# Start-up synchronization of the Pool engine in a two-layer attention and mixture-of-experts kernel in raw per-engine blocks

A Trainium2 kernel in raw Bass, reviewed for correctness before it was run.

## The reference

~~~python
import numpy as np
import jax
import jax.numpy as jnp
def _softmax(x, axis=-1):
    return jax.nn.softmax(x, axis=axis)
def _gelu(x):
    return jax.nn.gelu(x, approximate=True)
def _silu(x):
    return jax.nn.silu(x)
def _sigmoid(x):
    return jax.nn.sigmoid(x)
def _layernorm(x, axis=-1, eps=1e-05):
    m = jnp.mean(x, axis=axis, keepdims=True)
    v = jnp.var(x, axis=axis, keepdims=True)
    return (x - m) / jnp.sqrt(v + eps)
def _scatter_add(tgt, idx, src, axis=0):
    return tgt.at[idx].add(src)
def _segment_sum(src, seg, n):
    return jax.ops.segment_sum(src, seg, n)
kernel_name = 'mk_prb_d2_jaxref_r8_e9495f'
def setup_inputs(seed: int=0):
    np.random.seed(seed)
    _w = jnp.asarray
    def _L0_attn_setup():
        import jax, jax.numpy as jnp
        import numpy as np
        D = 128
        H = 16
        HD = D // H
        EPS = 1e-06
        def _rmsnorm(x, w):
            xf = x.astype(jnp.float32)
            var = jnp.mean(xf * xf, axis=-1, keepdims=True)
            return (w * (xf * jax.lax.rsqrt(var + EPS))).astype(x.dtype)
        key = jax.random.key(seed)
        ks = jax.random.split(key, 10)
        B, N = (2, 256)
        s = 0.02
        return {'x': jax.random.normal(ks[0], (B, N, D), jnp.float32), 'Wq': jax.random.normal(ks[1], (D, D + H), jnp.float32) * s, 'bq': jnp.zeros((D + H,), jnp.float32), 'Wk': jax.random.normal(ks[2], (D, D), jnp.float32) * s, 'bk': jnp.zeros((D,), jnp.float32), 'Wv': jax.random.normal(ks[3], (D, D), jnp.float32) * s, 'bv': jnp.zeros((D,), jnp.float32), 'Wo': jax.random.normal(ks[4], (D, D), jnp.float32) * s, 'bo': jnp.zeros((D,), jnp.float32), 'qn_w': jnp.ones((HD,), jnp.float32), 'kn_w': jnp.ones((HD,), jnp.float32)}
    _L0_attn_in = _L0_attn_setup()
    def _L0_ffn_setup():
        import jax, jax.numpy as jnp
        import numpy as np
        B, S, D = (2, 256, 128)
        E, K, F = (16, 2, 64)
        FS = 128
        key = jax.random.key(seed)
        ks = jax.random.split(key, 8)
        def w(k, shape, fan_in):
            return jax.random.normal(k, shape, jnp.float32) / np.sqrt(fan_in).astype(np.float32)
        return {'x': jax.random.normal(ks[0], (B, S, D), jnp.float32), 'Wr': w(ks[1], (D, E), D), 'Wg': w(ks[2], (E, D, F), D), 'Wu': w(ks[3], (E, D, F), D), 'Wd': w(ks[4], (E, F, D), F), 'Sg': w(ks[5], (D, FS), D), 'Su': w(ks[6], (D, FS), D), 'Sd': w(ks[7], (FS, D), FS)}
    _L0_ffn_in = _L0_ffn_setup()
    def _L1_attn_setup():
        import jax, jax.numpy as jnp
        import numpy as np
        NUM_HEADS = 16
        key = jax.random.key(seed)
        kx, kq, kk, kv = jax.random.split(key, 4)
        N, S, D = (2, 512, 128)
        scale = 1.0 / np.sqrt(D)
        x = jax.random.normal(kx, (N, S, D), dtype=jnp.float32)
        Wq = jax.random.normal(kq, (D, D), dtype=jnp.float32) * scale
        Wk = jax.random.normal(kk, (D, D), dtype=jnp.float32) * scale
        Wv = jax.random.normal(kv, (D, D), dtype=jnp.float32) * scale
        return {'x': x, 'Wq': Wq, 'Wk': Wk, 'Wv': Wv}
    _L1_attn_in = _L1_attn_setup()
    def _L1_ffn_setup():
        import jax, jax.numpy as jnp
        import numpy as np
        E = 8
        TOPK = 2
        def _moe_forward(x, Wg, W1, W2, W3):
            B, S, D = x.shape
            xt = x.reshape(-1, D)
            T = xt.shape[0]
            logits = xt @ Wg.T
            scores = jax.nn.softmax(logits, axis=-1)
            w, idx = jax.lax.top_k(scores, TOPK)
            w = w / (w.sum(axis=-1, keepdims=True) + 1e-20)
            cw = jnp.zeros((T, E), xt.dtype).at[jnp.arange(T)[:, None], idx].add(w)
            h = jax.nn.silu(jnp.einsum('td,ehd->teh', xt, W1)) * jnp.einsum('td,ehd->teh', xt, W3)
            out = jnp.einsum('teh,edh->ted', h, W2)
            y = jnp.einsum('te,ted->td', cw, out)
            return y.reshape(B, S, D)
        key = jax.random.key(seed)
        k0, k1, k2, k3, k4 = jax.random.split(key, 5)
        B, S, D, H = (1, 256, 128, 352)
        scale = 0.02
        x = jax.random.normal(k0, (B, S, D), jnp.float32)
        Wg = jax.random.normal(k1, (E, D), jnp.float32) * scale
        W1 = jax.random.normal(k2, (E, H, D), jnp.float32) * scale
        W2 = jax.random.normal(k3, (E, D, H), jnp.float32) * scale
        W3 = jax.random.normal(k4, (E, H, D), jnp.float32) * scale
        return {'x': x, 'Wg': Wg, 'W1': W1, 'W2': W2, 'W3': W3}
    _L1_ffn_in = _L1_ffn_setup()
    _d = {'L0_attn_x': _L0_attn_in['x'], 'L0_attn_Wq': _L0_attn_in['Wq'], 'L0_attn_bq': _L0_attn_in['bq'], 'L0_attn_Wk': _L0_attn_in['Wk'], 'L0_attn_bk': _L0_attn_in['bk'], 'L0_attn_Wv': _L0_attn_in['Wv'], 'L0_attn_bv': _L0_attn_in['bv'], 'L0_attn_Wo': _L0_attn_in['Wo'], 'L0_attn_bo': _L0_attn_in['bo'], 'L0_attn_qn_w': _L0_attn_in['qn_w'], 'L0_attn_kn_w': _L0_attn_in['kn_w'], 'L0_ffn_Wr': _L0_ffn_in['Wr'], 'L0_ffn_Wg': _L0_ffn_in['Wg'], 'L0_ffn_Wu': _L0_ffn_in['Wu'], 'L0_ffn_Wd': _L0_ffn_in['Wd'], 'L0_ffn_Sg': _L0_ffn_in['Sg'], 'L0_ffn_Su': _L0_ffn_in['Su'], 'L0_ffn_Sd': _L0_ffn_in['Sd'], 'L1_attn_Wq': _L1_attn_in['Wq'], 'L1_attn_Wk': _L1_attn_in['Wk'], 'L1_attn_Wv': _L1_attn_in['Wv'], 'L1_ffn_Wg': _L1_ffn_in['Wg'], 'L1_ffn_W1': _L1_ffn_in['W1'], 'L1_ffn_W2': _L1_ffn_in['W2'], 'L1_ffn_W3': _L1_ffn_in['W3']}
    _x0 = _d['L0_attn_x']
    _d['L0_attn_x'] = jax.random.normal(jax.random.fold_in(jax.random.key(seed), 1), (4, 512, 128), dtype=_x0.dtype)
    del _x0
    return _d
def reference(L0_attn_x, L0_attn_Wq, L0_attn_bq, L0_attn_Wk, L0_attn_bk, L0_attn_Wv, L0_attn_bv, L0_attn_Wo, L0_attn_bo, L0_attn_qn_w, L0_attn_kn_w, L0_ffn_Wr, L0_ffn_Wg, L0_ffn_Wu, L0_ffn_Wd, L0_ffn_Sg, L0_ffn_Su, L0_ffn_Sd, L1_attn_Wq, L1_attn_Wk, L1_attn_Wv, L1_ffn_Wg, L1_ffn_W1, L1_ffn_W2, L1_ffn_W3):
    def _L0_attn_ref(x, Wq, bq, Wk, bk, Wv, bv, Wo, bo, qn_w, kn_w):
        import jax, jax.numpy as jnp
        import numpy as np
        D = 128
        H = 16
        HD = D // H
        EPS = 1e-06
        def _rmsnorm(x, w):
            xf = x.astype(jnp.float32)
            var = jnp.mean(xf * xf, axis=-1, keepdims=True)
            return (w * (xf * jax.lax.rsqrt(var + EPS))).astype(x.dtype)
        B, N, _ = x.shape
        qg = x @ Wq + bq
        Q, gate = (qg[..., :D], qg[..., D:])
        K = x @ Wk + bk
        V = x @ Wv + bv
        Q = Q.reshape(B, N, H, HD).transpose(0, 2, 1, 3)
        K = K.reshape(B, N, H, HD).transpose(0, 2, 1, 3)
        V = V.reshape(B, N, H, HD).transpose(0, 2, 1, 3)
        Q = _rmsnorm(Q, qn_w)
        K = _rmsnorm(K, kn_w)
        scores = jnp.einsum('bhqd,bhkd->bhqk', Q, K) / jnp.sqrt(jnp.float32(HD))
        attn = jax.nn.softmax(scores.astype(jnp.float32), axis=-1).astype(Q.dtype)
        out = jnp.einsum('bhqk,bhkd->bhqd', attn, V)
        out = out.transpose(0, 2, 1, 3)
        out = out * jax.nn.sigmoid(gate)[..., None]
        out = out.reshape(B, N, D)
        return out @ Wo + bo
    def _L0_ffn_ref(x, Wr, Wg, Wu, Wd, Sg, Su, Sd):
        import jax, jax.numpy as jnp
        import numpy as np
        B, S, D = (2, 256, 128)
        E, K, F = (16, 2, 64)
        FS = 128
        b, s, d = x.shape
        T = b * s
        xf = x.reshape(T, d)
        shared = jax.nn.silu(xf @ Sg) * (xf @ Su) @ Sd
        probs = jax.nn.softmax(xf @ Wr, axis=-1)
        topk_p, topk_i = jax.lax.top_k(probs, K)
        n_exp = Wr.shape[1]
        cw = jnp.zeros((T, n_exp), x.dtype).at[jnp.arange(T)[:, None], topk_i].add(topk_p)
        def step(acc, ew):
            wg, wu, wd, c = ew
            y = jax.nn.silu(xf @ wg) * (xf @ wu) @ wd
            return (acc + y * c[:, None], None)
        routed, _ = jax.lax.scan(step, jnp.zeros_like(xf), (Wg, Wu, Wd, cw.T))
        return (routed + shared).reshape(b, s, d)
    def _L1_attn_ref(x, Wq, Wk, Wv):
        import jax, jax.numpy as jnp
        import numpy as np
        NUM_HEADS = 16
        N, S, D = x.shape
        H = NUM_HEADS
        hd = D // H
        q = (x @ Wq.T).reshape(N, S, H, hd).transpose(0, 2, 1, 3)
        k = (x @ Wk.T).reshape(N, S, H, hd).transpose(0, 2, 1, 3)
        v = (x @ Wv.T).reshape(N, S, H, hd).transpose(0, 2, 1, 3)
        energy = jnp.einsum('nhqd,nhkd->nhqk', q, k)
        attn = jax.nn.softmax(energy / jnp.sqrt(jnp.float32(hd)), axis=3)
        out = jnp.einsum('nhql,nhld->nhqd', attn, v)
        return out.transpose(0, 2, 1, 3).reshape(N, S, D)
    def _L1_ffn_ref(x, Wg, W1, W2, W3):
        import jax, jax.numpy as jnp
        import numpy as np
        E = 8
        TOPK = 2
        def _moe_forward(x, Wg, W1, W2, W3):
            B, S, D = x.shape
            xt = x.reshape(-1, D)
            T = xt.shape[0]
            logits = xt @ Wg.T
            scores = jax.nn.softmax(logits, axis=-1)
            w, idx = jax.lax.top_k(scores, TOPK)
            w = w / (w.sum(axis=-1, keepdims=True) + 1e-20)
            cw = jnp.zeros((T, E), xt.dtype).at[jnp.arange(T)[:, None], idx].add(w)
            h = jax.nn.silu(jnp.einsum('td,ehd->teh', xt, W1)) * jnp.einsum('td,ehd->teh', xt, W3)
            out = jnp.einsum('teh,edh->ted', h, W2)
            y = jnp.einsum('te,ted->td', cw, out)
            return y.reshape(B, S, D)
        return _moe_forward(x, Wg, W1, W2, W3)
    x = L0_attn_x
    xn = _layernorm(x, axis=-1)
    x = x + _L0_attn_ref(xn, L0_attn_Wq, L0_attn_bq, L0_attn_Wk, L0_attn_bk, L0_attn_Wv, L0_attn_bv, L0_attn_Wo, L0_attn_bo, L0_attn_qn_w, L0_attn_kn_w) + _L0_ffn_ref(xn, L0_ffn_Wr, L0_ffn_Wg, L0_ffn_Wu, L0_ffn_Wd, L0_ffn_Sg, L0_ffn_Su, L0_ffn_Sd)
    xn = _layernorm(x, axis=-1)
    x = x + _L1_attn_ref(xn, L1_attn_Wq, L1_attn_Wk, L1_attn_Wv) + _L1_ffn_ref(xn, L1_ffn_Wg, L1_ffn_W1, L1_ffn_W2, L1_ffn_W3)
    return x
_drawn_inputs = setup_inputs
def setup_inputs(seed=0):
    import zlib
    import numpy as np
    out = dict(_drawn_inputs(seed))
    spreads = {'L0_attn_bq': (0.0, 0.8),
     'L0_attn_bk': (0.0, 0.8),
     'L0_attn_bv': (0.0, 0.653),
     'L0_attn_bo': (0.0, 0.1),
     'L0_attn_qn_w': (1.0, 0.6),
     'L0_attn_kn_w': (1.0, 0.6)}
    factors = {'L0_attn_Wq': 8.0,
     'L0_attn_Wk': 8.0,
     'L0_attn_Wv': 8.0,
     'L0_attn_Wo': 5.08,
     'L1_ffn_Wg': 8.0,
     'L1_ffn_W1': 8.0,
     'L1_ffn_W2': 8.0,
     'L1_ffn_W3': 8.0,
     'L1_attn_Wq': 2.84,
     'L1_attn_Wk': 2.796}
    for name, (base, spread) in spreads.items():
        noise = np.random.default_rng([zlib.crc32(name.encode()), seed]).standard_normal(out[name].shape)
        drawn = base * np.exp(spread * noise) if base else spread * noise
        out[name] = jnp.asarray(drawn.astype(out[name].dtype))
    for name, factor in factors.items():
        out[name] = (out[name] * factor).astype(out[name].dtype)
    return out
~~~

## The kernel before

This version failed with a data race:

~~~text
RaceCondition: Serialization hazard (Pool instruction with Q7 core 0 writing SBUF partitions 64-79 then Pool instruction with Q7 core 4 writing SBUF partitions 64-79): the earlier instruction is Pool instruction #5 and engine Pool is only synchronized with Pool instructions through #4 when the current instruction issues; two Q7 cores both reading, or both writing, the same 16 SBUF partitions at the same time can corrupt data and hang the Pool engine (seen on trn2 hardware). Make the Pool engine wait for the earlier instruction's completion before it issues the current one.
Earlier instruction:
I-2443 :  PL Memset out=[dt.float32@k_stack_0_set+262144:[[4096, 32], [1, 4096]]] mode=Const constant=1065369472  update:S[ones_set_0]++1
Current instruction:
I-2456 :  PL TensorTensor wait:S[var_done_0]>=1 out=[dt.float32@rstd_0_set:[[4, 128], [1, 4]]] in=[dt.float32@var_eps_0_set:[[4, 128], [1, 4]], dt.float32@minus_half_0_set:[[1, 128], [0, 4]]] op=AluOpType.pow  update:S[rstd_done_0]++1
~~~

Parts that the change does not touch are left out, as marked.

~~~python
import concourse.bass as bass
from concourse import mybir
from contextlib import ExitStack
import struct
F32 = mybir.dt.float32
BF16 = mybir.dt.bfloat16
ACT = mybir.ActivationFunctionType
ALU = mybir.AluOpType
AXIS = mybir.AxisListType
B, N, D = 4, 512, 128
H, HD = 16, 8
P = 128
J = N // P
G, HG = 4, 4
VW = 32
STACK = 9 * HD
MAXROWS = 3
SLOTS = 3
BANK = 512
R = 3
LN_EPS = 1e-5
RMS_EPS = 1e-6
SCALE = float(HD) ** -0.5
TWO_ONES = struct.unpack("<f", b"\x80\x3f\x80\x3f")[0]
NOT_THERE = -1.0
TAKEN = -2.0
class Tally:
    def __init__(self, nc, ctx, name, per, credit=0):
        self.sem = ctx.enter_context(nc.semaphore(name))
# ... lines 30 to 34 left out
def stages(layer, main, setup):
    C = layer["chunks"]
# ... lines 37 to 119 left out
FILLS = {"XT", "QK", "VG", "MS", "CW", "BC", "GU", "M", "NT", "E", "AT", "OT", "YT"}
def layer_block(nc, layer, x_all, hbm):
    n, E, C = layer["n"], layer["E"], layer["chunks"]
    VGW = layer["vgw"]
# ... lines 124 to 127 left out
    with ExitStack() as ctx:
        def sb(name, shape, dt=F32):
            return ctx.enter_context(nc.sbuf_tensor(f"{name}_{n}", shape, dt))
# ... lines 131 to 197 left out
        slot = [ctx.enter_context(nc.psum_tensor(f"slot{s}_{n}", [P, 2 * BANK], F32)) for s in range(SLOTS)]
        pv_ps = ctx.enter_context(nc.psum_tensor(f"pv_ps_{n}", [P, BANK], F32))
        y_ps = ctx.enter_context(nc.psum_tensor(f"y_ps_{n}", [P, BANK], F32))
# ... lines 201 to 204 left out
        loaded = [ctx.enter_context(nc.semaphore(f"loaded{k}_{n}")) for k in range(4)]
        consts_set = ctx.enter_context(nc.semaphore(f"consts_set_{n}"))
        ones_set = ctx.enter_context(nc.semaphore(f"ones_set_{n}"))
        sel_set = ctx.enter_context(nc.semaphore(f"sel_set_{n}"))
        carried = ctx.enter_context(nc.semaphore(f"carried_{n}"))
# ... lines 210 to 261 left out
        def _(sp):
# ... lines 263 to 276 left out
            else:
                for part in range(3):
                    rows = min(P, 352 - part * P)
                    sp.dma_start(w_down[0:rows, part:C:3, :],
                                 hbm["down"][:, part * P:part * P + rows, :].rearrange("e f d -> f e d"))\
                      .then_inc(loaded[3], 16)
            sp.wait_ge(ones_set, 1)
            def turn(ph, i):
                for stage in ph.order:
# ... lines 286 to 523 left out
                        nc.scalar.activation(mxT[:, g, :], ps[:, 0:BANK].bitcast(BF16)[0:3 * HG, 0:N], ACT.Copy)\
                            .then_inc(slot_free, 1)
                    elif kind == "E":
                        g, j, half = stage[1:]
                        sc.wait_ge(filled(ph, stage), filled_at(ph, i, stage))
                        if half == 0:
                            sc.wait_ge(p_used.sem, p_used.at(i, g * J + j + 1 - J))
                        nc.scalar.activation(probsT[:, j, 2 * half:2 * half + 2, :],
                                             ps[:].rearrange("p (a t) -> p a t", a=2), ACT.Exp, scale=SCALE)\
                            .then_inc(slot_free, 1)
                    elif kind == "PO":
                        g = stage[1]
                        sc.wait_ge(p_used.sem, p_used.at(i, (g + 1) * J))
                        nc.scalar.activation(pv_sb[:, g % 2, :], pv_ps[:], ACT.Copy).then_inc(pv_out.sem, 1)
                    elif kind == "OT":
                        sc.wait_ge(filled(ph, stage), filled_at(ph, i, stage))
                        nc.scalar.activation(attT[:], ps[:, 0:N], ACT.Copy).then_inc(slot_free, 1)
                    elif kind == "YT":
                        if n == 0:
                            sc.wait_ge(y_full.sem, y_full.at(i, 1))
                            nc.scalar.activation(y_sb[:], y_ps[:], ACT.Identity, bias=cols[:, 4:5])\
                                .then_inc(y_out.sem, 1)
                        else:
                            sc.wait_ge(h_used.sem, h_used.at(i, C))
                            nc.scalar.activation(y_sb[:], y_ps[:], ACT.Copy).then_inc(y_out.sem, 1)
            turn(first, -1)
            with sc.Fori(0, B - 1, 1) as i:
                turn(body, i)
            turn(last, B - 1)
        @block.vector
        def _(ve):
            used = [0]
            def link(ph, i, ins, alone=False):
                used[0] += 1
                ins.then_inc(dve_chain.sem, 1)
                ve.wait_ge(dve_chain.sem, ph.link(i, "dve", used[0]))
                if alone:
                    carry(ve)
            nc.vector.memset(minus_half[:], -0.5).then_inc(consts_set, 1)
            nc.vector.memset(v[:], 1.0).then_inc(consts_set, 1)
            nc.vector.memset(probs[:], NOT_THERE).then_inc(consts_set, 1)
            nc.vector.memset(top2[:], NOT_THERE).then_inc(consts_set, 1)
            ve.wait_ge(loaded[0], 96 if n == 0 else 32)
            nc.vector.tensor_copy(ident_b[:], ident[:]).then_inc(sel_set, 1)
            ve.wait_ge(consts_set, 4)
            def turn(ph, i):
                used[0] = 0
                for stage in ph.order:
                    kind = stage[0]
                    if stage in ph.ring:
                        ps = slot[ph.slot(stage)]
                        slot_free = emptied(ph, stage)
                    if kind == "LN":
                        for j in range(J):
                            last = nc.vector.bn_stats(stats[:, j, :], x_all[:, bass.ds(i * J + (J + j), 1), :].rearrange("p a d -> p (a d)"))
                        link(ph, i, last, alone=True)
                        for j in range(J):
                            last = nc.vector.bn_aggr(mv[:, j, :], stats[:, j, :])
                        link(ph, i, last)
                        nc.vector.tensor_scalar(var_eps[:], mv[:, :, 1], LN_EPS, None, ALU.add).then_inc(var_done.sem, 1)
                    elif kind == "XN":
                        ve.wait_ge(rstd_done.sem, rstd_done.next(i, 1))
                        for j in range(J):
                            last = nc.vector.tensor_scalar(xn[:, j, :], x_all[:, bass.ds(i * J + (J + j), 1), :].rearrange("p a d -> p (a d)"),
                                                           mv[:, j, 0:1], rstd[:, j:j + 1], ALU.subtract, ALU.mult)
                        last.then_inc(ln_done.sem, 1)
                    elif kind == "VG":
                        ve.wait_ge(filled(ph, stage), filled_at(ph, i, stage))
                        both = ps[:].rearrange("p (a t) -> p a t", a=2)[:, :, 0:2 * VGW].rearrange("p a (b w) -> p a b w", b=2)
                        v4 = v_next[:].rearrange("p (a b) d -> p a b d", a=2)
                        if n == 0:
                            bv = bias_vg[:, 0:D].unsqueeze(1).unsqueeze(1).broadcast_to([P, 2, 2, D])
                            nc.vector.tensor_tensor(v4, both[:, :, :, 0:D], bv, ALU.add)
                            bg = bias_vg[:, D:D + H].unsqueeze(1).unsqueeze(1).broadcast_to([P, 2, 2, H])
                            nc.vector.tensor_tensor(gate[:].rearrange("p (a b) e -> p a b e", a=2), both[:, :, :, D:D + H],
                                                    bg, ALU.add).then_inc(gate_raw.sem, 1)
                        else:
                            nc.vector.tensor_copy(v4, both[:, :, :, 0:D])
                        nc.vector.tensor_copy(logits[:].rearrange("p (a b) e -> p a b e", a=2), both[:, :, :, VGW - E:VGW])\
                            .then_inc(slot_free, 1)
                    elif kind == "RC":
                        k = stage[1]
                        if k == 0:
                            ve.wait_ge(emptied(ph, ("MS",)), emptied_at(ph, i, ("MS",)))
                        quarter = rinv[:].rearrange("p a t -> p (a t)")[:, k * 256:(k + 1) * 256]
                        nc.vector.reciprocal(quarter, quarter).then_inc(rc_done.sem, 1)
                    elif kind == "QN":
                        ve.wait_ge(rc_done.sem, rc_done.next(i, 4))
                        for a in range(2):
                            nc.vector.scalar_tensor_tensor(out=qk[:, a, :], in0=qk_raw[:, a, :], scalar=cols[:, 2 + a:3 + a],
                                                           in1=rinv[:, a, :], op0=ALU.mult, op1=ALU.mult)\
                                .then_inc(qk_done.sem, 1)
                    elif kind == "HAND":
                        nc.vector.tensor_copy(xnT[:], xnT_next[:]).then_inc(hand_done.sem, 1)
                        ve.wait_ge(p_used.sem, p_used.next(i, 0))
                        ve.wait_ge(emptied(ph, ("VG",)), emptied_at(ph, i, ("VG",)))
                        nc.vector.tensor_copy(v[:, :, :, 0:HD], v_next[:].rearrange("p j (h d) -> p j h d", h=H))\
                            .then_inc(hand_v_done.sem, 1)
                        if n == 0:
                            ve.wait_ge(gate_tanh.sem, gate_tanh.next(i, 1))
                            link(ph, i, nc.vector.tensor_scalar(gate_sig[:], gate[:], 1.0, 0.5, ALU.add, ALU.mult))
                    elif kind == "RT":
                        ve.wait_ge(emptied(ph, ("VG",)), emptied_at(ph, i, ("VG",)))
                        link(ph, i, nc.vector.tensor_reduce(lmax[:], logits[:], AXIS.X, ALU.max))
                        nc.vector.tensor_tensor(logits[:], logits[:], lmax[:].unsqueeze(2).broadcast_to([P, J, E]),
                                                ALU.subtract).then_inc(logits_done.sem, 1)
                    elif kind == "RW":
                        p = probs[:, :, 0:E]
                        ve.wait_ge(exp_routed.sem, exp_routed.next(i, 1))
                        link(ph, i, nc.vector.tensor_reduce(psum_[:], p, AXIS.X, ALU.add))
                        link(ph, i, nc.vector.reciprocal(psum_[:], psum_[:]))
                        link(ph, i, nc.vector.tensor_tensor(p, p, psum_[:].unsqueeze(2).broadcast_to([P, J, E]), ALU.mult),
                             alone=True)
                        for j in range(J):
                            last = nc.vector.max(top8[:, j, :], probs[:, j, 0:E])
                        link(ph, i, last)
                        link(ph, i, nc.vector.tensor_copy(top2[:, :, 0:2], top8[:, :, 0:2]), alone=True)
                        for j in range(J):
                            last = nc.vector.match_replace(marked[:, j, :], top2[:, j, :], probs[:, j, :], TAKEN)
                        link(ph, i, last)
                        c_in = nc.vector.scalar_tensor_tensor(out=cw[:], in0=marked[:, :, 0:E], scalar=(NOT_THERE + TAKEN) / 2,
                                                              in1=p, op0=ALU.is_lt, op1=ALU.mult)
                        if n == 0:
                            c_in.then_inc(cw_done.sem, 1)
                        else:
                            link(ph, i, c_in)
                            link(ph, i, nc.vector.tensor_tensor(psum_[:], top8[:, :, 0], top8[:, :, 1], ALU.add))
                            link(ph, i, nc.vector.tensor_scalar(psum_[:], psum_[:], 1e-20, None, ALU.add))
                            link(ph, i, nc.vector.reciprocal(psum_[:], psum_[:]))
                            nc.vector.tensor_tensor(cw[:], cw[:], psum_[:].unsqueeze(2).broadcast_to([P, J, E]), ALU.mult)\
                                .then_inc(cw_done.sem, 1)
                    elif kind == "BC":
                        e = stage[1]
                        ve.wait_ge(filled(ph, stage), filled_at(ph, i, stage))
                        if n == 1:
                            if e == 0:
                                ve.wait_ge(hand_done.sem, hand_done.at(i, 1))
                            nc.vector.tensor_tensor(xe[:, e % 2, :], xnT[:], ps[:, 0:N], ALU.mult).then_inc(slot_free, 1)
                        else:
                            c = e + 1
                            ve.wait_ge(h_done.sem, h_done.at(i, c + 1 - R))
                            nc.vector.tensor_tensor(upc[:, c % R, :], up[:, c % R, :], ps[:, 0:N], ALU.mult)\
                                .then_inc(slot_free, 1)
                    elif kind == "GU":
                        c = stage[1]
                        rows = chunk_rows(c)
                        ve.wait_ge(actgu.sem, actgu.at(i, 2 * (c + 1)))
                        ve.wait_ge(h_done.sem, h_done.at(i, c + 1 - R))
                        ve.wait_ge(filled(ph, stage), filled_at(ph, i, stage))
                        nc.vector.scalar_tensor_tensor(out=act[0:rows, c % R, :], in0=th[0:rows, c % R, :], scalar=1.0,
                                                       in1=ps[0:rows, 0:N], op0=ALU.add, op1=ALU.mult)\
                            .then_inc(slot_free, 1)
                    elif kind == "M":
                        g, u = stage[1], stage[2]
                        hh, j0 = u // 2, 2 * (u % 2)
                        ve.wait_ge(filled(ph, stage), filled_at(ph, i, stage))
                        nc.vector.tensor_reduce(mx[:, g, hh, j0:j0 + 2], ps[:].rearrange("p (a t) -> p a t", a=2),
                                                AXIS.X, ALU.max).then_inc(slot_free, 1)
                    elif kind == "AT":
                        g = stage[1]
                        ve.wait_ge(filled(ph, stage), filled_at(ph, i, stage))
                        src = ps[:, 0:N].rearrange("p (j h c) -> p j h c", j=J, h=HG)
                        link(ph, i, nc.vector.reciprocal(inv[:], src[:, :, :, HD]))
                        use = inv
                        if n == 0:
                            link(ph, i, nc.vector.tensor_tensor(inv2[:], inv[:], gate_sig[:, :, g * HG:(g + 1) * HG], ALU.mult))
                            use = inv2
                        dst = att[:, :, g * HG * HD:(g + 1) * HG * HD].rearrange("p j (h d) -> p j h d", h=HG)
                        nc.vector.tensor_tensor(dst, src[:, :, :, 0:HD], use[:].unsqueeze(3).broadcast_to([P, J, HG, HD]),
                                                ALU.mult).then_inc(slot_free, 1)
                    elif kind == "YT":
                        ve.wait_ge(filled(ph, stage), filled_at(ph, i, stage))
                        xs = x_all[:, bass.ds(i * J, J), :]
                        y = ps[:, 0:N].rearrange("p (j d) -> p j d", j=J)
                        if n == 0:
                            nc.vector.tensor_tensor(xs, xs, y, ALU.add).then_inc(slot_free, 1)
                        else:
                            ve.wait_ge(out_dma.sem, out_dma.at(i, 0))
                            nc.vector.tensor_tensor(out_sb[:], xs, y, ALU.add).then_inc(slot_free, 1)
                            ve.wait_ge(emptied(ph, stage), emptied_at(ph, i, stage))
                            nc.vector.tensor_tensor(out_sb[:], out_sb[:], att[:], ALU.add).then_inc(out_done.sem, 1)
                assert used[0] == ph.links["dve"], (n, ph.main, ph.setup, used, ph.links)
            turn(first, -1)
            ve.wait_ge(loaded[1], 16)
            nc.vector.tensor_copy(select[:], select_f[:]).then_inc(sel_set, 1)
            with ve.Fori(0, B - 1, 1) as i:
                turn(body, i)
            turn(last, B - 1)
        @block.gpsimd
        def _(gp):
            used = [0]
            def link(ph, i, ins):
                used[0] += 1
                ins.then_inc(pool_chain.sem, 1)
                gp.wait_ge(pool_chain.sem, ph.link(i, "pool", used[0]))
                carry(gp)
            nc.gpsimd.memset(k_stack[64:96].rearrange("p h t -> p (h t)").bitcast(F32), TWO_ONES).then_inc(ones_set, 1)
            for t in (*free, parts_out, h_done, h_used, p_used, pv_out, y_out, out_dma):
                gp.sem_inc(t.sem, t.credit)
            gp.wait_ge(consts_set, 4)
            def turn(ph, i):
                used[0] = 0
                for stage in ph.order:
                    kind = stage[0]
                    if kind == "LN":
                        gp.wait_ge(var_done.sem, var_done.next(i, 1))
                        nc.gpsimd.tensor_tensor(rstd[:], var_eps[:], minus_half[:].broadcast_to([P, J]), ALU.pow)\
                            .then_inc(rstd_done.sem, 1)
                    elif kind == "SQ":
                        gp.wait_ge(qkraw_done.sem, qkraw_done.next(i, 1))
                        gp.wait_ge(emptied(ph, ("QK",)), emptied_at(ph, i, ("QK",)))
                        nc.gpsimd.tensor_tensor(squares[:], qk_raw[:], qk_raw[:], ALU.mult).then_inc(sq_done.sem, 1)
                    elif kind == "PT":
                        gp.wait_ge(hi_done.sem, hi_done.next(i, 1))
                        link(ph, i, nc.gpsimd.tensor_tensor(rest[:], qk[:], parts[:, :, 0], ALU.subtract))
                        link(ph, i, nc.gpsimd.tensor_tensor(parts[:, :, 1], qk[:], parts[:, :, 0], ALU.subtract))
                        nc.gpsimd.tensor_tensor(parts[:, :, 2], rest[:], parts[:, :, 1], ALU.subtract)\
                            .then_inc(parts_done.sem, 1)
                    elif kind == "RW":
                        gp.wait_ge(cw_done.sem, cw_done.next(i, 1))
                        carry(gp)
                        link(ph, i, nc.gpsimd.tensor_copy(cw_parts[:, :, 0, :], cw[:]))
                        link(ph, i, nc.gpsimd.tensor_tensor(cw_rest[:], cw[:], cw_parts[:, :, 0, :], ALU.subtract))
                        link(ph, i, nc.gpsimd.tensor_copy(cw_parts[:, :, 1, :], cw_rest[:]))
                        nc.gpsimd.tensor_tensor(cw_parts[:, :, 2, :], cw_rest[:], cw_parts[:, :, 1, :], ALU.subtract)\
                            .then_inc(cwp_done.sem, 1)
                    elif kind == "GU":
                        c = stage[1]
                        rows = chunk_rows(c)
                        if n == 1 or c == 0:
                            gp.wait_ge(emptied(ph, ("GU", c)), emptied_at(ph, i, ("GU", c)))
                            gp.wait_ge(h_used.sem, h_used.at(i, c + 1 - R))
                            nc.gpsimd.tensor_tensor(hid[0:rows, c % R, :], act[0:rows, c % R, :], up[0:rows, c % R, :],
                                                    ALU.mult).then_inc(h_done.sem, 1)
                    elif kind == "BC" and n == 0:
                        c = stage[1] + 1
                        gp.wait_ge(emptied(ph, ("GU", c)), emptied_at(ph, i, ("GU", c)))
                        gp.wait_ge(emptied(ph, stage), emptied_at(ph, i, stage))
                        gp.wait_ge(h_used.sem, h_used.at(i, c + 1 - R))
                        nc.gpsimd.tensor_tensor(hid[:, c % R, :], act[:, c % R, :], upc[:, c % R, :],
                                                ALU.mult).then_inc(h_done.sem, 1)
                    elif kind == "M" and stage[2] == 7:
                        g = stage[1]
                        for u in range(8):
                            if all(ph.slot(("M", g, w)) != ph.slot(("M", g, u)) for w in range(u + 1, 8)):
                                gp.wait_ge(emptied(ph, ("M", g, u)), emptied_at(ph, i, ("M", g, u)))
                        carry(gp)
                        hi, mid, lo = (mx_parts[:, g, :, a, :] for a in range(3))
                        link(ph, i, nc.gpsimd.tensor_scalar(mx_neg[:], mx[:, g].rearrange("p h j -> p j h"), -1.0, None, ALU.mult))
                        link(ph, i, nc.gpsimd.tensor_copy(hi, mx_neg[:]))
                        link(ph, i, nc.gpsimd.tensor_tensor(mx_rest[:], mx_neg[:], hi, ALU.subtract))
                        link(ph, i, nc.gpsimd.tensor_copy(mid, mx_rest[:]))
                        nc.gpsimd.tensor_tensor(lo, mx_rest[:], mid, ALU.subtract).then_inc(mxp_done.sem, 1)
                assert used[0] == ph.links["pool"], (n, ph.main, ph.setup, used, ph.links)
            turn(first, -1)
            with gp.Fori(0, B - 1, 1) as i:
                turn(body, i)
            turn(last, B - 1)
def layers():
    return (
        {"n": 0, "E": 16, "chunks": 9, "hidden": 9 * P, "vgw": D + H + 16, "att_cols": 2 * D + (D + H + 16) + D,
         "span": 4.2, "lag": 1.5, "values": 3.6,
         "links": {"dve": (10, 8), "pool": (9, 12)}},
        {"n": 1, "E": 8, "chunks": 24, "hidden": 8 * 352, "vgw": D + 8, "att_cols": 2 * D + (D + 8),
         "span": 4.4, "lag": 2.5, "values": 3.6,
         "links": {"dve": (13, 4), "pool": (9, 12)}},
    )
def two_layers(nc, h0, h1):
    with ExitStack() as ctx:
        x_all = ctx.enter_context(nc.sbuf_tensor("x_all", [P, B * J, D], F32))
        l0, l1 = layers()
        layer_block(nc, l0, x_all, h0)
        layer_block(nc, l1, x_all, h1)
def kernel(**inputs):
    import numpy as np
    import concourse.bacc as bacc
    from concourse.bass_utils import run_bass_kernel_spmd
    x = {k: np.asarray(a) for k, a in inputs.items()}
    by_d = np.arange(D).reshape(H, HD).T.reshape(D)
    per_d = np.repeat(np.arange(HD), H)
    f0, f1 = x["L0_ffn_Wg"], x["L1_ffn_W1"]
    def side(a):
        return np.transpose(a, (1, 0, 2)).reshape(D, -1)
    wq0 = x["L0_attn_Wq"]
    eye = np.eye(P, dtype=np.float32)
    sel0 = np.zeros((3, 16, 8, P), np.float32)
    sel1 = np.zeros((3, 8, 8, P), np.float32)
    for c in range(8):
        sel0[:, 2 * c, c, 0:64] = 1.0
        sel0[:, 2 * c + 1, c, 64:128] = 1.0
        sel1[:, c, c, :] = 1.0
    head_mean = (np.arange(P)[:, None] % H == np.arange(P)[None] % H).astype(np.float32) / HD
    arrays0 = {
        "x": x["L0_attn_x"].reshape(B * N, D),
        "ident": eye,
        "select": sel0.reshape(48, 8 * P),
        "head_mean": head_mean,
        "cols": np.stack([x["L0_attn_bq"][:D][by_d], x["L0_attn_bk"][by_d], x["L0_attn_qn_w"][per_d],
                          x["L0_attn_kn_w"][per_d], x["L0_attn_bo"], np.full(D, RMS_EPS, np.float32)], axis=1),
        "bias_vg": np.concatenate([x["L0_attn_bv"], x["L0_attn_bq"][D:]]),
        "att": np.concatenate([wq0[:, :D][:, by_d], x["L0_attn_Wk"][:, by_d], x["L0_attn_Wv"], wq0[:, D:],
                               x["L0_ffn_Wr"], x["L0_attn_Wo"]], axis=1),
        "gate": np.concatenate([x["L0_ffn_Sg"], side(x["L0_ffn_Wg"])], axis=1),
        "up": np.concatenate([x["L0_ffn_Su"], side(x["L0_ffn_Wu"])], axis=1),
        "down": np.concatenate([x["L0_ffn_Sd"][None], x["L0_ffn_Wd"].reshape(8, P, D)]).transpose(1, 0, 2),
    }
    arrays1 = {
        "ident": eye,
        "select": sel1.reshape(24, 8 * P),
        "att": np.concatenate([x["L1_attn_Wq"].T[:, by_d], x["L1_attn_Wk"].T[:, by_d], x["L1_attn_Wv"].T,
                               x["L1_ffn_Wg"].T], axis=1),
        "gate": side(np.transpose(x["L1_ffn_W1"], (0, 2, 1))),
        "up": side(np.transpose(x["L1_ffn_W3"], (0, 2, 1))),
        "down": np.transpose(x["L1_ffn_W2"], (0, 2, 1)),
    }
    nc = bacc.Bacc("TRN2", target_bir_lowering=False, num_devices=1)
    given, hbm = {}, []
    for n, arrays in enumerate((arrays0, arrays1)):
        aps = {}
        for name, a in arrays.items():
            a = np.ascontiguousarray(a)
            full = f"in{n}_{name}"
            given[full] = a
            aps[name] = nc.dram_tensor(full, a.shape, mybir.dt.from_np(a.dtype), kind="ExternalInput").ap()
        aps["parts"] = nc.dram_tensor(f"parts{n}", (B, 2, 3, P, N), BF16, kind="Internal").ap()
        aps["maxima"] = nc.dram_tensor(f"maxima{n}", (B, G, 3 * HG, N), BF16, kind="Internal").ap()
        hbm.append(aps)
    hbm[1]["out"] = nc.dram_tensor("out", (B, N, D), F32, kind="ExternalOutput").ap()
    two_layers(nc, hbm[0], hbm[1])
    r = run_bass_kernel_spmd(nc, [given], core_ids=[0])
    return r.results[0]["out"]
~~~

## The change

The kernel runs two transformer layers on five engines with hand-placed semaphores, and Pool takes the layer-norm power, squares, bf16 splits and part of the expert products. At the start of each layer Pool fills partitions 64 to 95 of `k_stack` with packed bf16 ones, grants the ring credits and waits for the constants. The change also makes Pool wait for its own fill to complete before its first stage, so that the Q7 cores filling those partitions have finished before other cores write them. It reuses `ones_set`, which the fill already increments.

~~~diff
--- before.py
+++ after.py
@@ -720,8 +720,9 @@
             nc.gpsimd.memset(k_stack[64:96].rearrange("p h t -> p (h t)").bitcast(F32), TWO_ONES).then_inc(ones_set, 1)
             for t in (*free, parts_out, h_done, h_used, p_used, pv_out, y_out, out_dma):
                 gp.sem_inc(t.sem, t.credit)
             gp.wait_ge(consts_set, 4)
+            gp.wait_ge(ones_set, 1)
             def turn(ph, i):
                 used[0] = 0
                 for stage in ph.order:
                     kind = stage[0]
~~~

## The check

The check is the build for the chip, then a run in the instruction-level simulator with its race detector on. The run must end, and the outputs must be finite and agree with the reference within bounds. The ways it can end:

A. it passes
B. a data race: two accesses to the same memory (SBUF, PSUM or DRAM) that nothing orders, a PSUM bank conflict among them
C. a semaphore race: a wait that different increments can meet, or an increment or clear that is not ordered with a wait and can change what the wait sees
D. deadlock or hang: instructions wait on each other for ever, whether the build finds the cycle, the simulator stops, or the run times out
E. NaN or inf turns up in an output or on the way
F. wrong values: finite, but they differ from the reference by more than the check allows
G. a read of memory that was never written or still holds another tile's data, or an access out of bounds
H. the build refuses the kernel: no space, an operand or instruction that the hardware rules do not allow, or a check of the builder such as low-precision accumulation
I. the chip stops the program with an error

## The review, before the run

**The reported hazard.** The fill `nc.gpsimd.memset(k_stack[64:96]...)` starts at partition 64. The detector assigns partitions 64-79 to Q7 core 0, so cores count from the instruction's start partition. The next Pool compute instruction is the `ALU.pow` into `rstd[:]`, which starts at partition 0, so its core 4 writes 64-79. The Trainium skill, page "GPSIMD Engine Reference", says a core starts the next instruction once its own share is done, so program order does not close this. The semaphore comes from the fill itself: `.then_inc(ones_set, 1)` is attached to the memset.

**Placement.** `gp.wait_ge(ones_set, 1)` stands after the fill and before `turn(first, -1)`. No Pool compute lies in between, only `gp.sem_inc` and waits. The instruction numbers agree: I-2443 to I-2456 leaves twelve, which fits ten credits (three of `free` plus seven) and two waits. The first pow now issues with Pool synchronized through #5.

**Counts.** `ones_set` gets one increment per layer in the code shown and is named per layer. Its two visible waiters, SP (`sp.wait_ge(ones_set, 1)`) and now Pool, both ask for 1. Neither visible waiter consumes or clears it, so only one increment can meet the wait.

**Deadlock.** The fill waits for nothing in its block and precedes the wait in Pool's own stream. Credits are granted before the wait, so no engine lacks a credit because of it. `consts_set` reaches 4 from four DVE memsets: the first three precede any DVE wait, and so does the fourth. There is no cycle.

**Other Pool instructions with a shifted core map.** Every other visible Pool operand starts at partition 0:
- `rstd`, `squares`, `rest`, `parts`, `cw_parts`, `cw_rest`, `mx_neg`, `mx_rest` and `mx_parts` use all partitions from 0.
- `hid[0:rows, ...]` may be shorter (352 = 128 + 128 + 96) but still starts at 0, so core k keeps partitions 16k to 16k+15.

The loop body therefore has no second pair of this kind.

**Pool read-after-write.** The `PT`, `RW` and `M` chains use `link`, which increments `pool_chain`, waits and carries. The last instruction of each chain signals its consumer. The next group's `mx_rest` write comes after two chain waits on later Pool instructions, so the previous `lo` has finished reading. The new line is not a `link`, so the `used[0] == ph.links["pool"]` assertion is unaffected.

**Shared rings.** `hid` is guarded by `h_used.at(i, c + 1 - R)`. `act` and `upc` are guarded by `h_done.at(i, c + 1 - R)` on DVE. The change leaves them alone.

**k_stack.** SP waits for the ones before its main turns. The visible ordering therefore still keeps later stack DMAs behind the fill.

**Least trusted place.** The start of layer 1 deserves the least trust. Its fill again starts at partition 64, while layer 0's last Pool instruction, probably a `hid` product, had core 4 on 64-79. The new wait stands after the fill and cannot order that pair; only the boundary between the two blocks can. The layers release and reallocate SBUF, and that boundary is likely a full barrier. An all-engine barrier contains a drain, which would synchronize Pool. The report also calls Pool synchronized through #4 before the fill, which suggests that start-up instructions are ordered in this way. The exit itself is not shown.

**Numerics, shapes and build.** No operand, dtype or shape changes. The top-2 marking (-1.0 padding, -2.0 taken, threshold -1.5) is consistent. The earlier run stopped near its start, so later stages lack evidence from that run.

Chances: A 0.75, B 0.11, C 0.03, D 0.03, E 0.01, F 0.04, G 0.01, H 0.01, I 0.01.

Forecast: A

## The result

The version passed the check.

## Why

The two runs differ by one line, `gp.wait_ge(ones_set, 1)`, so together they decide the main point. Without it the detector stopped at the fill and the `pow`. With it the build and both layers passed.

**The pair that raced.** The fill is `nc.gpsimd.memset(k_stack[64:96]...)`. Its output offset 262144 over a row of 4096 elements is partition 64, and it covers 32 partitions. The message puts Q7 core 0 on partitions 64-79 of that instruction. The `pow` writes `rstd[:]` over 128 partitions from 0, and the message puts core 4 on the same sixteen. By the same rule core 1 and core 5 meet on partitions 80-95. The two outputs are different tensors; the hazard is two cores writing one group of partitions, not one set of bytes.

**Why the older waits did not help.** `gp.wait_ge(consts_set, 4)` counts four DVE memsets, and `var_done` is also raised by DVE. Neither needs the fill to be complete. The first failure shows that no other path ordered the pair either.

**Why the new wait does.** `.then_inc(ones_set, 1)` is on the memset itself, so the increment marks its completion. The wait stands before `turn(first, -1)`, and no Pool compute instruction lies between the two. One wait per layer is enough for this pair, because the fill runs once per layer.

**Why it does not hang.** In Pool's code order the fill comes first, then the credits, then the two waits. In the code shown the fill waits for nothing in its block, and the level is 1 against one increment. SP also waits for 1, and neither visible wait lowers the semaphore.

**The rest of Pool's work.** The other visible Pool operands start at partition 0, including `hid[0:rows, c % R, :]` with fewer rows, so a core keeps its own sixteen partitions. Chains that read an earlier Pool result go through `link`, which increments `pool_chain` and waits.

Slips that would break it, none of them run:
- The wait placed before the memset: Pool, the waiter, would come first in its own stream, and the memset that raises `ones_set` would stand behind it, so Pool would stop for ever.
- A level of 2: only one increment is visible, so Pool would wait for ever.
- The increment moved from the memset to a following `gp.sem_inc`: it would no longer be attached to the instruction whose completion matters.
- The wait moved behind the first `LN` stage: the reported pair would be unordered again.

**What the evidence does not settle.** Layer 1 has its own fill at partition 64, after layer 0's last Pool instruction. The new wait comes after that fill and cannot order that pair. The pass shows that the detector reported nothing there, but the end of the block that would order it is not visible. The pass also gives no margin: how close the values come to the bounds is not shown.

## On a chip

The tool message says the hazard was seen on trn2 hardware, and the code now orders the reported pair by the fill's completion, so that protection does not depend on timing. No chip run is shown, so speed and the chip's own numerics are open; the Trainium skill, page "ScalarE: Activation LUTs", gives a measured `exp` error of up to 165 ULP for inputs in [1,2), and nothing shown says whether the simulator reproduces it.

## The review in hindsight

The forecast was right. The deciding step was to see that the increment is "attached to the memset", that the wait lies between the fill and the first Pool compute, and that every other visible Pool operand starts at partition 0. The search for a second pair with a shifted core map was the right one, and it led to the start of layer 1, a place the new line cannot cover.

Two supporting arguments were weaker than they sounded. "I-2443 to I-2456 leaves twelve, which fits ten credits" assumes that `free` holds three entries, which is not visible, and counts two separate waits, although the message prints `wait:S[var_done_0]>=1` on the `pow` itself. And "calls Pool synchronized through #4 before the fill" misreads the message, which says through #4 "when the current instruction issues", that is, at the `pow`. It therefore says little about whether Pool was synchronized when the fill began, and so little about the layer boundary. The forecast did not need either argument.

## What to carry to other kernels

On Pool, program order does not order one Q7 core against another. When a Pool instruction starts at a partition other than 0, list the Pool instructions on both sides that no wait for the earlier one's completion separates from it and work out which Q7 core touches each group of sixteen partitions, even if the tensors differ. Order such a pair by a Pool wait on a semaphore that the earlier instruction itself increments; for a wait on another engine's semaphore, check that its increment depends on the earlier instruction's completion. Check that the wait stands after the increment's instruction in Pool's own stream and asks for no more than will be given, and that other increments cannot meet it.
